# A change to a kernel

A Trainium2 kernel in raw Bass. Each change is traced through the code before it is run; then its result is given, and at the end why.

## The inputs

From the reference program:

~~~python
kernel_name = 'mk_vit_tower_d2_tok_img768_r4_172b73'
~~~

The reference program's inputs, by name, type and shape:

~~~text
x: float32 [128, 3, 64, 64]
L0_tok_ln_gamma: float32 [3840]
L0_tok_ln_beta: float32 [3840]
L0_tok_W: float32 [192, 3840]
L0_tok_b: float32 [192]
L0_attn_w_qkv: float32 [576, 192]
L0_attn_b_qkv: float32 [576]
L0_attn_w_proj: float32 [192, 192]
L0_attn_b_proj: float32 [192]
L0_ffn_gate_w: float32 [192, 4]
L0_ffn_gate_b: float32 [4]
L0_ffn_gate_center: float32 [4]
L0_ffn_w1: float32 [4, 192, 768]
L0_ffn_b1: float32 [4, 768]
L0_ffn_w2: float32 [4, 768, 192]
L0_ffn_b2: float32 [4, 192]
L1_attn_w_key: float32 [512, 192]
L1_attn_w_value: float32 [512, 192]
L1_attn_w_query: float32 [512, 192]
L1_attn_w_gate: float32 [8, 192]
L1_attn_w_out: float32 [192, 512]
L1_ffn_w_fc: float32 [192, 6144]
L1_ffn_w_proj: float32 [6144, 192]
L1_ffn_w_gate: float32 [192, 8]
~~~

## The kernel

This version passes the check below. Parts that the changes do not touch are left out, as marked.

~~~python
from contextlib import ExitStack
import concourse.bass as bass
from concourse import mybir
F32 = mybir.dt.float32
BF16 = mybir.dt.bfloat16
I32 = mybir.dt.int32
I16 = mybir.dt.int16
U32 = mybir.dt.uint32
ALU = mybir.AluOpType
ACT = mybir.ActivationFunctionType
AX = mybir.AxisListType
IMGS, CH, SIDE = 128, 3, 64
PATCH = 16
GRID = SIDE // PATCH
NTOK = GRID * GRID
TOKS = IMGS * NTOK
DIM = 192
# ... lines 18 to 31 left out
TILES0 = (TOKS + E0 * 127) // 128
TILES1 = (2 * TOKS + E1 * 127) // 128
NH1, DK1 = 8, 64
C_ID, C_TRI, C_ONE = 0, 128, 256
# ... lines 36 to 42 left out
C_END = C_SEG + E0 * 16 + E1 * 32
# ... lines 44 to 60 left out
def build(nc, x_strips, x_blocks, tok_w, tok_w_un, tok_gb, tok_b, consts, qkv_w, qkv_b, proj_w, proj_b,
          gate0_w, gate0_b, ffn0_a, ffn0_b, ffn0_2, ffn0_b2, lin_q, lin_kT, lin_vT, lin_oT, lin_gT,
          gate1_w, ffn1_a, ffn1_b, ffn1_2, rows0, rows1, made0, made1, out):
    with ExitStack() as ctx:
# ... lines 65 to 67 left out
        def sem(name):
            if name not in sems:
                sems[name] = ctx.enter_context(nc.semaphore(name))
            return sems[name]
        cst = sb("cst", [128, C_END])
        h = sb("h", [128, NTOK, DIM])
        xn = sb("xn", [128, NTOK, DIM])
        xT0 = sb("xT0", [128, TOKS])
        xT1 = sb("xT1", [128, TOKS])
        arena = sb("arena", [128, 33024])
        stat = sb("stat", [128, 512])
        def view(off, shape, dt=F32, parts=slice(0, 128)):
            words = 1
            for n in shape:
                words *= n
            if dt in (BF16, I16):
                words //= 2
            v = arena[parts, off:off + words]
            if dt != F32:
                v = v.bitcast(dt)
            if len(shape) == 2:
                v = v.rearrange("p (a b) -> p a b", a=shape[0])
            if len(shape) == 3:
                v = v.rearrange("p (a b c) -> p a b c", a=shape[0], b=shape[1])
            if len(shape) == 4:
                v = v.rearrange("p (a b c d) -> p a b c d", a=shape[0], b=shape[1], c=shape[2])
            return v
        ident = cst[:, C_ID:C_ID + 128]
        ones = cst[:, C_ONE:C_ONE + 128]
        mask_a, mask_b = cst[:, C_PA:C_PA + 1], cst[:, C_PB:C_PB + 1]
# ... lines 98 to 115 left out
        rows2 = view(at, [2, 4, 10]); at += 80
        assert at <= 33024
        tok_bc = sb("tok_bc", [128, 2, DIM])
        tok_b_row = sb("tok_b_row", [1, DIM])
        wnat = sb("wnat", [128, 7, DIM])
        wT0 = sb("wT0", [128, 576])
        wT1 = sb("wT1", [K1 + 1, 576])
        wp_bf = sb("wp_bf", [96, 2, DIM], BF16)
        wpT0 = sb("wpT0", [128, DIM], BF16)
        wpT1 = sb("wpT1", [K1 + 3, DIM], BF16)
        proj_b_col = sb("proj_b_col", [96, 2])
        wrow = sb("wrow", [96, 2, 3, 128])
        low = sb("low", [128, 7, DIM])
        identb_sb = sb("identb", [128, 128], BF16)
        pbc = sb("pbc", [128, 2, DIM])
        f0_at = 21504
        F1 = dict(n=1, E=E1, sel=2, tiles=TILES1, rows=K1, w1a=ffn1_a, w1b=ffn1_b, w2=view(0, [E1 * HCH * DIM]),
                  seg=C_SEG + E0 * 16, src=rows1, made=made1)
        F0 = dict(n=0, E=E0, sel=1, tiles=TILES0, rows=K1 + 1, w1a=ffn0_a, w1b=ffn0_b, w2=view(f0_at, [E0 * HCH * DIM]),
                  seg=C_SEG, src=rows0, made=made0)
        b2_all = low.rearrange("p a b -> p (a b)")[:, 512:512 + E0 * DIM]
        up_at = f0_at + E0 * HCH * DIM
        w_up = view(up_at, [6, UPW])
        assert up_at + 6 * UPW <= 33024
        b1_rows = sb("b1_rows", [E0 * HCH, 128])
        b1_all = sb("b1_all", [128, E0 * HCH])
        gate_w0 = [sb("gate0_w0", [128, E0]), sb("gate1_w0", [128, E1])]
        gate_w1 = [sb("gate0_w1", [128, E0]), sb("gate1_w1", [128, E1])]
        gate_c = sb("gate_c", [128, E0])
        gate_neg = [[sb(f"gate{n}_neg{c}", [rows, E]) for c, rows in enumerate((128, K1))] for n, E in enumerate((E0, E1))]
        gate_b = sb("gate_b", [128, E0])
        rt = sb("rt", [128, 1664])
        from_i = sb("from_i", [128, 40], I32)
        to_i = sb("to_i", [128, 40], I32)
        iota_bf = sb("iota_bf", [128, 128], BF16)
        below_bf, ones_bf = sb("below_bf", [128, 128], BF16), sb("ones_bf", [128, 128], BF16)
        te_i = sb("te_i", [1, 4, 40], I32)
        pk = sb("pk", [128, 2, NTOK])
        xnf = xn[:].rearrange("p a b -> p (a b)")
        hT = xnf[:, 2 * HID:4 * HID].rearrange("p (a b) -> p a b", a=2)
# ... lines 156 to 162 stand in the diff
        wkT0 = view(at, [512]); at += 512
        wkT1 = view(at, [512]); at += 512
        wvT0 = view(at, [512]); at += 512
        wvT1 = view(at, [512]); at += 512
        woT = view(at, [4, DIM]); at += 4 * DIM
        wgT0 = view(at, [8]); at += 8
        wgT1 = view(at, [8]); at += 8
        wgx0 = view(at, [8, 16]); at += 128
        wgx1 = view(at, [8, 16]); at += 128
        k0bd = view(at, [4, 32]); at += 128
        v0bd = view(at, [4, 32]); at += 128
        A0 = view(at, [128]); at += 128
        A1 = view(at, [128]); at += 128
        Bo = view(at, [DIM]); at += DIM
        PT = view(at, [TOKS]); at += TOKS
        ltmp = view(at, [64]); at += 64
        first0 = view(at, [NTOK]); at += NTOK
        first1 = view(at, [NTOK]); at += NTOK
        assert at <= f0_at
        def triples_of(eng, tiles, step):
            rounds = (tiles - 9) // 6
            for k in (0, 3):
                step(k, k, 0)
            with eng.Fori(1, 1 + rounds) as j:
                for u in (0, 3):
                    step(6 * j + u, u, j)
            for k in range(6 + 6 * rounds, tiles - 2, 3):
                step(k, k % 6, k // 6)
        def in_first(n, u, buffers):
            return (TILES0 + buffers - 1 - u) // buffers if n else 0
        def result_bank(k, tiles):
            return 0 if isinstance(k, int) and k == tiles - 2 else 7
        def up_bank(u, half):
            return 1 + 2 * (u % 3) + half
        def in_tile(F):
            per = 16 * F["sel"]
            return xT1[:, 512:512 + per * F["tiles"]].bitcast(BF16).rearrange("p (c a k) -> p c a k", c=per, a=2)
        def one_hot(F):
            cols = 16 * F["E"] * F["sel"]
            return rt[:, 512:512 + cols // 2].bitcast(BF16)
# ... lines 203 to 206 left out
        q0 = view(8192, [TOKS]); q1 = view(10240, [TOKS])
# ... lines 208 to 218 left out
        aqT0 = view(10752, [TOKS], BF16); aqT1 = view(11776, [TOKS], BF16)
# ... lines 220 to 236 left out
        def of_row(x, i):
            return x.rearrange("p (b t) -> p b t", t=NTOK)[:, :, 4 * i:4 * i + 4]
# ... lines 239 to 253 left out
        def lg_of(n, E):
            return ps[:, (4, 1)[n], 0:NTOK * E].rearrange("p (t e) -> p t e", e=E)
        def qk_ps(n, parts):
            return ps[parts, QK_BANKS[n % 4], :]
        @block.sync
        def _(sp):
            def weights_in(b):
                if inner(b):
                    sp.dma_start(w_un[:, 3 * b:3 * b + 3, :], tok_w_un[:, 3 * b:3 * b + 3, :]).then_inc(sem(f"w_in{b}"), 16)
                for P in range(2):
                    k = w_chunk(P, b)
                    sp.dma_start(w_sh[:, k:k + 3, :], tok_w[:, k:k + 3, :]).then_inc(sem(f"w_in{b}"), 16)
            def blocks_in(start, end):
                for m in range(start, end):
                    if m >= 4:
                        sp.wait_ge(sem("blk_read"), m - 3)
                    sp.dma_start(blkbuf[:, m % 4], x_blocks[:, 4 * m:4 * m + 4, :]).then_inc(sem(f"blk_in{m % 4}"), 16)
            sp.dma_start(gb[:], tok_gb).then_inc(sem("gb_in"), 16)
            weights_in(-1)
            sp.dma_start(xs[:, 0, 1::2], x_strips[:, 0, 1::2]).then_inc(sem("x0_in1"), 16)
            weights_in(1)
            sp.dma_start(xs[:, 0, 0::2], x_strips[:, 0, 0::2]).then_inc(sem("x0_in0"), 16)
            weights_in(0)
            weights_in(2)
            sp.dma_start(xs[:, 1], x_strips[:, 1]).then_inc(sem("x_in1"), 16)
            blocks_in(0, 4)
            sp.dma_start(xs[:, 3], x_strips[:, 3]).then_inc(sem("x_in3"), 16)
            sp.dma_start(cst[:], consts).then_inc(sem("cst_in"), 16)
            sp.dma_start(tok_b_row[:], tok_b).then_inc(sem("tok_b_in"), 16)
            blocks_in(4, 8)
            sp.dma_start(xs[:, 2], x_strips[:, 2]).then_inc(sem("x_in2"), 16)
            blocks_in(8, 16)
            for tile, part, row, n in QKV_TILES:
                sp.dma_start(wnat[part:part + n, tile, :], qkv_w[row:row + n, :]).then_inc(sem("wnat_in"), 16)
                col = 128 * tile + part
                sp.dma_start(wT1[K1:K1 + 1, col:col + n], qkv_b[:, row:row + n]).then_inc(sem("bias_in"), 16)
            for c in range(2):
                sp.dma_start(wnat[0:96, 5 + c, :], proj_w[96 * c:96 * c + 96, :]).then_inc(sem("wnat_in"), 16)
            for c in range(2):
                sp.dma_start(proj_b_col[:, c:c + 1], proj_b[:, 96 * c:96 * c + 96].rearrange("o a -> a o")).then_inc(sem("bias_in"), 16)
            sp.dma_start(b1_rows[:], ffn0_b[K1:K1 + 1, :].rearrange("o (a b) -> (o a) b", b=128)).then_inc(sem("bias_in"), 16)
            sp.dma_start(gate_w0[0][:], gate0_w[0:128, :]).then_inc(sem("gate_in"), 16)
            sp.dma_start(gate_w1[0][0:K1], gate0_w[128:DIM, :]).then_inc(sem("gate_in"), 16)
            sp.dma_start(gate_b[:], gate0_w[DIM:DIM + 1, :].to_broadcast([128, E0])).then_inc(sem("gate_in"), 16)
# ... lines 298 to 303 stand in the diff
                    sp.dma_start(F["src"].rearrange("(b t) c -> b t c", t=NTOK)[:, 4 * i:4 * i + 4, :],
                                 xn[:, 4 * i:4 * i + 4, :]).then_inc(sem(f"rows_out{F['n']}"), 16)
            def up_weights(F):
                n = F["n"]
                sp.wait_ge(sem(f"tiles_ready{n}"), 1)
                for k in range(F["tiles"]):
                    u = k % 6
                    if k >= 6:
                        sp.wait_ge(sem(f"a_ps{n}"), 2 * (k - 5))
                    e = sp.value_load(te_i[0:1, 0, k:k + 1], min_val=0, max_val=HID * (F["E"] - 1))
                    sp.dma_start(w_up[:, u, 0:HID], F["w1a"][:, bass.ds(e, HID)]).then_inc(sem(f"up_in{u}"), 16)
                    for half in range(2):
                        sp.dma_start(w_up[64 * half:64 * half + 64, u, HID:UPW],
                                     F["w1b"][0:K1, bass.ds(e + half * (HID // 2), HID // 2)]).then_inc(sem(f"up_in{u}"), 16)
            def outputs_in(F):
                n = F["n"]
                for u in range(3):
                    sp.wait_ge(sem(f"y_st{n}{u}"), 16 * ((F["tiles"] + 2 - u) // 3))
                made = F["made"][0:F["sel"] * TOKS, :].rearrange("(b r) c -> b r c", b=IMGS)
                for i in range(4):
                    r = slice(4 * F["sel"] * i, 4 * F["sel"] * (i + 1))
                    sp.dma_start(got[n][:, r, :], made[:, r, :]).then_inc(sem(f"back_{i}"), 16)
# ... lines 326 to 331 stand in the diff
                a, b = e * HCH * DIM, (e + 2) * HCH * DIM
                sp.dma_start(F1["w2"][:, a:b], ffn1_2[:, a:b]).then_inc(sem("ffn_in1"), 16)
            for dst, src in ((wqn, lin_q), (wkT0, lin_kT[0:128]), (wkT1[0:K1], lin_kT[128:DIM]), (wvT0, lin_vT[0:128]),
                             (wvT1[0:K1], lin_vT[128:DIM]), (woT, lin_oT), (wgT0, lin_gT[0:128]), (wgT1[0:K1], lin_gT[128:DIM])):
                sp.dma_start(dst, src).then_inc(sem("lin_in"), 16)
            outputs_in(F0)
            rows_out(F1)
            up_weights(F1)
            outputs_in(F1)
            for i in range(4):
                sp.wait_ge(sem("h_final"), i + 1)
                sp.dma_start(out[:, 4 * i:4 * i + 4, :], h[:, 4 * i:4 * i + 4, :]).then_inc(sem("out_done"), 16)
            sp.wait_ge(sem("out_done"), 64)
        @block.gpsimd
        def _(pool):
            steps = [0]
            def link(ins):
                steps[0] += 1
                ins.then_inc(sem("pool_step"), 1)
                pool.wait_ge(sem("pool_step"), steps[0])
            pool.memset(xT1[K1:128, :], 1.0).then_inc(sem("ones_row"), 1)
            pool.wait_ge(sem("ones_row"), 1)
            link(pool.memset(wnat[96:128, 5:7, :], 0.0))
            for w in gate_w1:
                pool.memset(w[K1:128], 0.0).then_inc(sem("gate_set"), 1)
            pool.memset(wnat[64:128, 4, :], 0.0).then_inc(sem("wnat_set"), 1)
            pool.wait_ge(sem("wnat_set"), 1)
            pool.wait_ge(sem("w_row"), 1)
            for n, (P, b) in enumerate(TRIPLES + [(None, 0), (None, 1)]):
                half = slice(3 * (n % 2), 3 * (n % 2) + 3)
                if n < 8:
                    k = w_chunk(P, b)
                    if n < 2:
                        link(pool.tensor_copy(sum_g[:, half], wg[:, k:k + 3, :]))
                    else:
                        link(pool.tensor_tensor(sum_g[:, half], sum_g[:, half], wg[:, k:k + 3, :], ALU.add))
                if n >= 2:
                    pool.wait_ge(sem("beta_scaled"), n + 1)
                    pool.tensor_tensor(sum_b[:, half], sum_b[:, half], prod[:, half], ALU.add).then_inc(sem("beta_added"), 1)
            pool.wait_ge(sem("beta_added"), 8)
            for s in (sum_g, sum_b):
                link(pool.tensor_tensor(s[:, 0:3, :], s[:, 0:3, :], s[:, 3:6, :], ALU.add))
                link(pool.tensor_tensor(s[:, 0, :], s[:, 0, :], s[:, 1, :], ALU.add))
                pool.tensor_tensor(s[:, 0, :], s[:, 0, :], s[:, 2, :], ALU.add).then_inc(sem("w_sums"), 1)
            pool.wait_ge(sem("o_ps"), 4)
            pool.memset(aqT1[K1:K1 + 3], 1.0).then_inc(sem("ones_row"), 1)
            def exchange(F):
                n, N = F["n"], F["tiles"]
                def load(k):
                    pool.indirect_dma_start(sx[:, k % 6], None, F["src"],
                                            bass.IndirectOffsetOnAxis(from_i[:, k:k + 1], 0)).then_inc(sem(f"sx_in{k % 6}"), 16)
                pool.wait_ge(sem(f"rows_out{n}"), 64)
                pool.wait_ge(sem("places"), 2 * n + 1)
                for k in range(10):
                    if k >= 6:
# ... lines 387 to 396 stand in the diff
            exchange(F0)
            exchange(F1)
        @block.scalar
        def _(act):
            steps = [0]
            def link(ins):
                steps[0] += 1
                ins.then_inc(sem("act_step"), 1)
                act.wait_ge(sem("act_step"), steps[0])
            act.wait_ge(sem("gb_in"), 16)
            for P, b in TRIPLES:
                k = w_chunk(P, b)
                act.wait_ge(sem(f"w_in{b}"), 48 if inner(b) else 32)
                for c in range(k, k + 3):
                    ins = act.activation(wg[:, c, :], w_sh[:, c, :], ACT.Copy, scale=gb[:, c:c + 1])
                ins.then_inc(sem("wg_scaled"), 1)
            for n, (P, b) in enumerate(TRIPLES + [(None, 0), (None, 1)]):
                if n >= 4:
                    act.wait_ge(sem("beta_added"), n - 3)
                for c in range(3):
                    src, col = (w_un[:, 3 * b + c, :], 54 + 3 * b + c) if P is None else (w_sh[:, w_chunk(P, b) + c, :], 30 + w_chunk(P, b) + c)
                    ins = act.activation((prod if n > 1 else sum_b)[:, 3 * (n % 2) + c, :], src, ACT.Copy, scale=gb[:, col:col + 1])
                ins.then_inc(sem("beta_scaled"), 1)
            act.wait_ge(sem("tok_bc_ps"), 1)
            act.activation(tok_bc[:], ps[:, 4:6, 0:DIM], ACT.Copy).then_inc(sem("tok_bc_ready"), 1)
            def norms(stage, i):
                for t in (4 * i + 2, 4 * i + 3):
                    ins = act.activation(xn[:, t, :], h[:, t, :], ACT.Identity, bias=stat[:, 480 + t:481 + t], scale=stat[:, 464 + t:465 + t])
                ins.then_inc(sem("xn_act"), 1)
            def all_norms(n):
                act.wait_ge(sem("near_xn"), 5 + 2 * n)
                for i in range(4):
                    for t in range(4 * i, 4 * i + 4):
                        ins = act.activation(xn[:, t, :], h[:, t, :], ACT.Identity, bias=stat[:, 480 + t:481 + t], scale=stat[:, 464 + t:465 + t])
                    ins.then_inc(sem("xn_act"), 1)
            def first_norms(n):
                act.wait_ge(sem("near_xn"), n + 1)
                norms(0, TOK_ROWS[n])
            def turned(n):
                i = TOK_ROWS[n]
# ... lines 437 to 578 left out
            def hot_rows(F):
                hot = in_tile(F)
                act.wait_ge(sem("hot"), F["n"] + 1)
                act.activation(hot[:, :, 1, :], hot[:, :, 0, :], ACT.Copy, scale=cst[:, C_P:C_P + 1]).then_inc(sem("hot_rows"), 1)
# ... lines 583 to 612 left out
            for t in range(NTOK // 2):
# ... lines 614 to 632 left out
        def _(pe):
# ... lines 634 to 636 left out
            def transposes(i):
# ... lines 638 to 644 left out
                for j in range(4):
                    pe.transpose(ps[:, bank, 128 * j:128 * j + 128], xn[:, 4 * row + j, 0:128], ident)
                for j in range(4):
                    mm = pe.transpose(ps[0:K1, bank + 1, 128 * j:128 * j + 128], xn[:, 4 * row + j, 128:DIM], ident)
                mm.then_inc(sem("xT_ps"), 1)
            def turn_rows(stage, i, ready):
                pe.wait_ge(sem("h_row"), ready)
                if i >= 2:
                    pe.wait_ge(sem("xT0_ready"), 4 * stage + i - 1)
                    pe.wait_ge(sem("xT1_ready"), 4 * stage + i - 1)
                bank = turn_bank(stage, i)
                for j in range(4):
                    pe.transpose(ps[:, bank, 128 * j:128 * j + 128], h[:, 4 * i + j, 0:128], ident)
                for j in range(4):
                    mm = pe.transpose(ps[0:K1, bank + 1, 128 * j:128 * j + 128], h[:, 4 * i + j, 128:DIM], ident)
                mm.then_inc(sem("xT_ps"), 1)
# ... lines 661 to 708 left out
            for n, (name, strip, P) in enumerate((("y0", 1, 1), ("y3", 3, 0), ("m2", 2, 2), ("y1", 1, 0), ("y2", 3, 1))):
# ... lines 710 to 717 left out
                for b in COLS:
                    if n >= 3 and b in (-1, 0):
                        pe.wait_ge(sem("x_less"), 2 * (n - 3) + 1 + (b == 0))
                    if (name, b) == ("m2", 1):
                        pe.wait_ge(sem("cst_in"), 16)
# ... lines 723 to 842 left out
            a0 = aqT0.rearrange("p (b t) -> p b t", t=NTOK)
            a1 = aqT1[0:K1 + 3].rearrange("p (b t) -> p b t", t=NTOK)
            for t in range(NTOK):
# ... lines 846 to 906 left out
                        if there(x):
                            up(k + x, (u + x) % 6, j + (u + x) // 6)
                    e2 = expert_of(k)
                    up_of(2)
                    for x in range(3):
                        rest(u + x)
                    for x in range(3):
                        turn_of(3 + x)
                        if x:
                            e2 = expert_of(k + x)
                        down(k + x, u + x, e2)
                        if x < 2:
                            up_of(3 + x)
                            if isinstance(k, int) and k + 4 == N and x == 0:
                                rest((u + 3) % 6)
                pe.wait_ge(sem(f"tiles_ready{n}"), 1)
                keep_clock(16 if n else 20, 3)
                turn(0, 0, 0)
                turn(1, 1, 0)
                up(0, 0, 0)
                turn(2, 2, 0)
                up(1, 1, 0)
                pe.wait_ge(sem(f"ffn_in{n}"), 16 if n == 0 else 16 * E1 // 2)
                triples_of(pe, N, step)
                if N % 3:
                    down(N - 1, (N - 1) % 6, expert_of(N - 1))
            pe.wait_ge(sem("scalars"), 3)
            keep_clock(18)
            turn_rows(1, 0, 1)
            turn_rows(1, 1, 1)
            logits(F0, 0)
            logits(F0, 1)
            turn_rows(1, 2, 2)
            turn_rows(1, 3, 2)
            logits(F0, 2)
            logits(F0, 3)
            router(F0)
            experts(F0)
            last = TILES0 - 1
# ... lines 946 to 952 stand in the diff
            pe.wait_ge(sem("xT0_ready"), 12)
            pe.wait_ge(sem("xT1_ready"), 12)
            pe.wait_ge(sem("lin_in"), 128)
            pe.wait_ge(sem("lin_set"), 1)
            pe.wait_ge(sem("first_x"), 1)
            for bank, w0, w1 in ((4, wkT0, wkT1), (5, wvT0, wvT1)):
                for c in range(4):
                    o = ps[:, bank, 128 * c:128 * c + NTOK]
                    pe.matmul(o, w0[:, 128 * c:128 * c + 128], first0, start=True, stop=False)
                    mm = pe.matmul(o, w1[:, 128 * c:128 * c + 128], first1, start=False, stop=True)
                mm.then_inc(sem("lin_kv"), 1)
            pe.matmul(ps[:, 6, 0:NTOK], wgx0.rearrange("p a b -> p (a b)"), first0, start=True, stop=False)
            pe.matmul(ps[:, 6, 0:NTOK], wgx1.rearrange("p a b -> p (a b)"), first1, start=False,
                      stop=True).then_inc(sem("lin_kv"), 1)
            pe.wait_ge(sem("lin_bd"), 1)
            for cols, rws, bank in ((slice(0, 128), slice(0, 128), 0), (slice(128, DIM), slice(0, K1), 1)):
                for c in range(4):
                    mm = pe.matmul(ps[rws, bank, 128 * c:128 * c + 32], wqn[:, c, cols], k0bd[:, c, :], start=True, stop=True,
                                   skip_group_check=True)
            mm.then_inc(sem("lin_ab"), 1)
            pe.wait_ge(sem("lin_bd"), 2)
            for c in range(4):
                mm = pe.matmul(ps[32 * c:32 * c + 32, 7, 0:DIM], v0bd[:, c, :], woT[:, c, :], start=True, stop=True)
            mm.then_inc(sem("lin_ab"), 1)
            pe.wait_ge(sem("lin_a"), 1)
            for half in range(2):
                for n in range(2):
                    tb = 2 * half + n
                    pe.matmul(ps[:, 2 + tb, :], A0, xT0[:, 512 * tb:512 * tb + 512], start=True, stop=False)
                for n in range(2):
                    tb, rws = 2 * half + n, slice(64 * n, 64 * n + 64)
                    pe.matmul(ps[:, 2 + tb, :], A1[rws], xT1[rws, 512 * tb:512 * tb + 512], start=False,
                              stop=True).then_inc(sem("lin_s"), 1)
            def out_products(i):
# ... lines 987 to 1007 stand in the diff
            experts(F1)
        @block.vector
        def _(dve):
            steps = [0]
            def link(ins):
                steps[0] += 1
                ins.then_inc(sem("dve_step"), 1)
                dve.wait_ge(sem("dve_step"), steps[0])
            def rsqrt(y, v, a, b):
                link(dve.tensor_scalar(a.bitcast(U32), v.bitcast(U32), 1, None, ALU.logical_shift_right))
                link(dve.tensor_scalar(y.bitcast(I32), a.bitcast(I32), -1.0, float(0x5F3759DF), ALU.mult, ALU.add))
                for _ in range(3):
                    link(dve.scalar_tensor_tensor(a, y, -0.5, y, ALU.mult, ALU.mult))
                    link(dve.tensor_tensor(b, a, v, ALU.mult))
                    link(dve.scalar_tensor_tensor(y, b, 1.5, y, ALU.add, ALU.mult))
            def layer_norm(i):
                st = stat[:, 16:40].rearrange("p (a b) -> p a b", a=4)
                mv = stat[:, 40:48].rearrange("p (a b) -> p a b", a=4)
                for j in range(4):
                    ins = dve.bn_stats(st[:, j], h[:, 4 * i + j, :])
                link(ins)
                for j in range(4):
                    ins = dve.bn_aggr(mv[:, j], st[:, j])
                link(ins)
                ve, a, b = (stat[:, 48 + 4 * n:52 + 4 * n] for n in range(3))
                y = stat[:, 464 + 4 * i:468 + 4 * i]
                link(dve.tensor_scalar(ve, mv[:, :, 1], LN_EPS, None, ALU.add))
                rsqrt(y, ve, a, b)
                dve.scalar_tensor_tensor(stat[:, 480 + 4 * i:484 + 4 * i], mv[:, :, 0], -1.0, y, ALU.mult,
                                         ALU.mult).then_inc(sem("near_xn"), 1)
                for j in range(2):
                    ins = dve.tensor_scalar(xn[:, 4 * i + j, :], h[:, 4 * i + j, :], mv[:, j, 0:1], y[:, j:j + 1],
                                            ALU.subtract, ALU.mult)
                ins.then_inc(sem("xn_ready"), 1)
            st = stat[:, 288:384].rearrange("p (a b) -> p a b", a=NTOK)
            def ln_stats(start, end):
                for t in range(start, end):
                    ins = dve.bn_stats(st[:, t], h[:, t, :])
                return ins
            def layer_norms(ins):
                mv = stat[:, 384:416].rearrange("p (a b) -> p a b", a=NTOK)
# ... lines 1049 to 1051 left out
                for t in range(NTOK):
# ... lines 1053 to 1079 left out
            dve.wait_ge(sem("cst_in"), 16)
# ... lines 1081 to 1111 left out
            def attention_weights():
# ... lines 1113 to 1130 left out
                def each(ap):
                    return ap.unsqueeze(2).to_broadcast([128, 7, DIM])
# ... lines 1133 to 1167 left out
            link(dve.tensor_scalar(above, cst[:, C_TILE:C_TILE + 9], 16.0, cst[:, C_P:C_P + 1], ALU.mult, ALU.is_le))
# ... lines 1169 to 1211 left out
            dve.wait_ge(sem("cst_in"), 16)
            dve.tensor_copy(iota_bf[:], cst[:, C_IOTA128:C_IOTA128 + 128])
            dve.tensor_copy(below_bf[:], cst[:, C_TRI:C_TRI + 128])
            dve.tensor_copy(ones_bf[:], ones)
            link(dve.tensor_scalar(stat[:, 268:270], cst[:, C_TILE:C_TILE + 2], K1 + 1.0, cst[:, C_P:C_P + 1], ALU.add, ALU.is_le))
            dve.tensor_scalar(stat[:, 268:270], stat[:, 268:270], -1.0, None, ALU.mult)
            dve.tensor_scalar(stat[:, 510:512].bitcast(I32), cst[:, C_PA:C_PA + 2], 2139095040.0, None, ALU.mult)
            link(dve.tensor_scalar(stat[:, 248:253], cst[:, C_TILE:C_TILE + 5], 32.0, cst[:, C_P:C_P + 1], ALU.mult, ALU.is_le))
# ... lines 1220 to 1280 left out
            def across(ap, part):
                return ap[:, part_of[part][1]].unsqueeze(2).to_broadcast([128, 96, 16])
# ... lines 1283 to 1361 left out
            for b in range(8):
                dve.wait_ge(sem("p_ps"), b + 1)
                ins = dve.tensor_tensor_reduce(pp[:, 2 * b:2 * b + 2, :], ps[:, b, 0:2 * DIM].rearrange("p (a c) -> p a c", a=2),
                                               pbc[:, 0:1, :].to_broadcast([128, 2, DIM]), 1.0, -3e38, ALU.mult, ALU.max,
# ... lines 1366 to 1372 left out
            for c in range(2):
# ... lines 1374 to 1379 left out
                hs = flat(h[:, 8 * c:8 * c + 8, :])
                dve.scalar_tensor_tensor(hs, half, scale, hs, ALU.mult, ALU.add).then_inc(sem("h_row"), 1)
                dve.wait_ge(sem("h_row"), c + 1)
                ins = ln_stats(4 * c, 4 + 12 * c)
            def choose(oh, p, most, ge, idx, E):
                iota = cst[:, C_IOTA:C_IOTA + E].unsqueeze(1).to_broadcast([128, NTOK, E])
                link(dve.tensor_reduce(most, p, AX.X, ALU.max))
                link(dve.tensor_tensor(ge, p, most.unsqueeze(2).to_broadcast([128, NTOK, E]), ALU.is_ge))
                link(dve.scalar_tensor_tensor(ge, ge, -8.0, iota, ALU.mult, ALU.add))
                link(dve.tensor_reduce(idx, ge, AX.X, ALU.min))
                return dve.scalar_tensor_tensor(oh, iota, 8.0, idx.unsqueeze(2).to_broadcast([128, NTOK, E]),
                                                ALU.subtract, ALU.is_equal)
            def route(F):
# ... lines 1393 to 1400 left out
                link(dve.tensor_tensor(lg, lg_of(n, E), stat[:, 464:480].unsqueeze(2).to_broadcast([128, NTOK, E]), ALU.mult))
                if n == 0:
                    link(dve.tensor_tensor(lg, lg, gate_b[:].unsqueeze(1).to_broadcast([128, NTOK, E]), ALU.add))
# ... lines 1404 to 1414 left out
                link(dve.tensor_tensor_scan(inc, cst[:, F["seg"]:F["seg"] + cols], sums, 0.0, ALU.mult, ALU.add))
# ... lines 1416 to 1423 left out
                link(dve.scalar_tensor_tensor(r3, first.unsqueeze(2).to_broadcast([128, E, per]), 128.0, r3, ALU.mult, ALU.add))
# ... lines 1425 to 1432 left out
                dve.tensor_tensor(hot[:, :, 0, :], cst[:, C_TILE:C_TILE + N].unsqueeze(1).to_broadcast(wide),
                                  tile.unsqueeze(2).to_broadcast(wide), ALU.is_equal).then_inc(sem("hot"), 1)
# ... lines 1435 to 1439 left out
                link(dve.tensor_tensor(tk, cst[0:1, C_TILE:C_TILE + N].unsqueeze(1).to_broadcast([1, E - 1, N]),
                                       first[0:1, 1:E].unsqueeze(2).to_broadcast([1, E - 1, N]), ALU.is_ge))
# ... lines 1442 to 1457 left out
                link(dve.tensor_scalar(dump, cst[:, C_TILE:C_TILE + N], 128.0, cst[:, C_P + 1 + n:C_P + 2 + n], ALU.mult, ALU.add))
# ... lines 1459 to 1465 left out
            def copies(F):
# ... lines 1467 to 1472 left out
                    dve.tensor_copy(sT[64:128, u, 128:256], ps[0:64, 0, 128:256]).then_inc(sem(f"x_out{n}"), 1)
                def result(k, u, j):
                    if n == 0:
                        e = dve.value_load(te_i[0:1, 2, bass.ds(k, 1)], min_val=0, max_val=(E0 - 1) * DIM)
                    dve.wait_ge(sem(f"b_ps{n}"), k + 1)
                    at_least(dve, sem(f"y_st{n}{u % 3}"), 32 * j + 16 * (u // 3))
                    if n == 0:
                        ins = dve.tensor_tensor(yo[:, u % 3], ps[:, result_bank(k, N), 0:DIM], b2_all[:, bass.ds(e, DIM)], ALU.add)
                    else:
                        ins = dve.tensor_copy(yo[:, u % 3], ps[:, result_bank(k, N), 0:DIM])
                    ins.then_inc(sem(f"y_out{n}"), 1)
                def step(k, u, j):
                    for b in range(3):
                        if not isinstance(k, int) or k + 3 + b < N:
                            turned(k + 3 + b, (u + 3 + b) % 6)
                        result(k + b, u + b, j)
                if n == 0:
                    dve.wait_ge(sem("b2_in"), 16)
                dve.wait_ge(sem(f"tiles_ready{n}"), 1)
                dve.wait_ge(sem(f"rows_out{n}"), 64)
                for k in range(3):
                    turned(k, k)
                triples_of(dve, N, step)
                if N % 3:
                    result(N - 1, (N - 1) % 6, (N - 1) // 6)
            layer_norms(ins)
            dve.wait_ge(sem("near_xn"), 5)
            route(F0)
            copies(F0)
            dve.wait_ge(sem("lin_in"), 128)
            dve.memset(k0bd, 0.0)
            dve.memset(v0bd, 0.0)
            dve.tensor_copy(wgx0, wgT0.unsqueeze(2).to_broadcast([128, 8, 16]))
            for w in (wkT1, wvT1, wgx1, first1):
                dve.memset(w[K1:128], 0.0)
            dve.tensor_copy(wgx1[0:K1], wgT1[0:K1].unsqueeze(2).to_broadcast([K1, 8, 16]))
            mean = ltmp[:, 16:20]
            link(dve.tensor_reduce(mean, wqn, AX.X, ALU.add))
            link(dve.tensor_scalar(mean, mean, -1 / DIM, None, ALU.mult))
# ... lines 1512 to 1521 stand in the diff
                for t in range(start, end):
                    ins = dve.tensor_scalar(h[:, t, :], h[:, t, :], stat[:, 448 + t:449 + t], stat[:, 480 + t:481 + t], ALU.mult, ALU.add)
                ins.then_inc(sem("h_plus"), 1)
            dve.wait_ge(sem("xT0_ready"), 12)
            dve.wait_ge(sem("xT1_ready"), 12)
            dve.wait_ge(sem("first_ps"), 1)
            fy, fm = ps[:, 6, 384:400], ps[:, 6, 400:416]
            dve.tensor_tensor(first0, xT0[:, 0::128], fy, ALU.mult)
            for n in range(2):
                r = slice(64 * n, 64 * n + 64)
                def odd(x):
                    return x.rearrange("p (m n j) -> p m n j", m=2, n=2)[:, :, n, :]
                ins = dve.tensor_tensor(odd(first1[0:K1]), odd(xT1[r, 0::128]), odd(fy[r]), ALU.mult)
            link(ins)
            dve.tensor_tensor(first0, first0, fm, ALU.add)
            dve.tensor_tensor(first1[0:K1], first1[0:K1], fm[0:K1], ALU.add).then_inc(sem("first_x"), 1)
            dve.wait_ge(sem("near_xn"), 6)
            plus_normed(8, 12)
            dve.wait_ge(sem("lin_set"), 1)
            for n, bd in enumerate((k0bd, v0bd)):
                dve.wait_ge(sem("lin_kv"), n + 1)
                for half in range(2):
                    r = slice(64 * half, 64 * half + 64)
                    ins = dve.tensor_copy(bd[r, :, 16 * half:16 * half + 16], ps[r, 4 + n, :].rearrange("p (c s) -> p c s", c=4)[:, :, 0:16])
                ins.then_inc(sem("lin_bd"), 1)
            dve.wait_ge(sem("lin_kv"), 3)
            link(dve.tensor_tensor(ltmp[:, 0:16], ps[:, 6, 0:16], cst[:, C_SEL:C_SEL + 16], ALU.mult))
            dve.tensor_reduce(stat[:, 500:501], ltmp[:, 0:16], AX.X, ALU.add).then_inc(sem("gate_logit"), 1)
            plus_normed(12, 16)
            dve.wait_ge(sem("gate_exp"), 1)
            link(dve.tensor_scalar(stat[:, 502:503], stat[:, 501:502], 1.0, None, ALU.add))
            link(dve.reciprocal(stat[:, 503:504], stat[:, 502:503]))
            dve.wait_ge(sem("lin_ab"), 2)
            link(dve.tensor_scalar(Bo, ps[:, 7, 0:DIM], stat[:, 503:504], None, ALU.mult))
            for tb in range(4):
                dve.wait_ge(sem("lin_s"), tb + 1)
                dec = cst[:, C_DEC + 4 * tb:C_DEC + 4 * tb + 4].unsqueeze(2).to_broadcast([128, 4, 128])
                dve.tensor_tensor(PT[:, 512 * tb:512 * tb + 512].rearrange("p (t b) -> p t b", t=4),
                                  ps[:, 2 + tb, :].rearrange("p (t b) -> p t b", t=4), dec, ALU.mult).then_inc(sem("lin_p"), 1)
            dve.wait_ge(sem("h_plus"), 3)
            for b in range(8):
                dve.wait_ge(sem("lin_o"), b + 1)
                for t in range(2 * b, 2 * b + 2):
# ... lines 1565 to 1573 stand in the diff
            copies(F1)
            for i in range(4):
                dve.wait_ge(sem(f"back_{i}"), 32)
                for s in range(2):
                    for t in range(4 * i, 4 * i + 4):
                        ins = dve.scalar_tensor_tensor(h[:, t, :], got[1][:, 2 * t + s, :], pk[:, s, t:t + 1], h[:, t, :], ALU.mult, ALU.add)
                    if s == 0:
                        link(ins)
                ins.then_inc(sem("h_final"), 1)
def constants():
    import numpy as np
    c = np.zeros((128, C_END), np.float32)
    p = np.arange(128)
    c[:, C_ID:C_ID + 128] = np.eye(128)
    c[:, C_TRI:C_TRI + 128] = p[:, None] < p[None, :]
    c[:, C_ONE:C_ONE + 128] = 1
    c[:, C_PA] = p // 16 % 2 == 0
    c[:, C_PB] = p // 16 % 2 == 1
    c[:, C_KE] = (p // 16 % 2 == 0) * HD ** -0.5
    c[:, C_KO] = (p // 16 % 2 == 1) * HD ** -0.5
    s, t = p[:, None] % NTOK, np.arange(NTOK)[None, :]
    c[:, C_DEC:C_DEC + NTOK] = np.where(s < t, 0.1 * 0.95 ** np.maximum(t - 1 - s, 0), 0)
    c[:, C_SEL:C_SEL + NTOK] = s == t
    c[:, C_IOTA:C_IOTA + 8] = np.arange(8)
    c[:, C_TILE:C_TILE + 40] = np.arange(40)
    c[:, C_P] = p
    c[:, C_P + 1] = TOKS + 1 + p
    c[:, C_P + 2] = 2 * TOKS + 1 + p
    c[:, C_IOTA128:C_IOTA128 + 128] = p[None, :]
    seg = np.ones((E0 * 16 + E1 * 32,))
    seg[0:E0 * 16:16] = 0
    seg[E0 * 16::32] = 0
    c[:, C_SEG:] = seg
    return c
def lay_out(inputs):
    import numpy as np
    a = {k: np.asarray(v) for k, v in inputs.items()}
    x = a["x"].reshape(IMGS, CH, NB, BLK, NB, BLK)
    rolled = np.roll(x, 1, axis=2).reshape(IMGS, CH, 4, 2, BLK, NB, BLK)
    d = {"x_strips": rolled.transpose(3, 4, 6, 2, 5, 1, 0).reshape(128, 4, NB, CH * IMGS),
# ... lines 1614 to 1651 left out
def kernel(**inputs):
# ... lines 1653 to 1657 left out
    args["out"] = nc.dram_tensor("out", (IMGS, NTOK, DIM), F32, kind="ExternalOutput").ap()
    for n, tiles in enumerate((TILES0, TILES1)):
        args[f"rows{n}"] = nc.dram_tensor(f"rows{n}", (TOKS, DIM), F32).ap()
        args[f"made{n}"] = nc.dram_tensor(f"made{n}", ((n + 1) * TOKS + 128 * tiles, DIM), F32).ap()
# ... lines 1662 to 1664 left out
~~~

## The check

Each version is built for the chip and then run in the instruction-level simulator with its race detector on. The run must end, and the outputs must be finite and agree with the reference within bounds. A version can fail by a data race, a semaphore race, a deadlock, NaN or inf, wrong values, a read of memory that it has not written, or a refusal by the build. The simulator fills memory that was never written with NaN and refuses most reads of bytes that still belong to an earlier tile.

## Change 1, to the kernel above

~~~diff
--- before.py
+++ after.py
@@ -156,7 +156,7 @@
         sT = xnf[:, 0:1536].rearrange("p (a b) -> p a b", a=6)
         sx = xT0[:, 0:6 * DIM].rearrange("p (a b) -> p a b", a=6)
         yo = xT0[:, 6 * DIM:9 * DIM].rearrange("p (a b) -> p a b", a=3)
-        got = [xn[:], view(0, [2 * NTOK, DIM])]
+        got = [h[:], view(0, [2 * NTOK, DIM])]
         place = xT0[:].bitcast(BF16).rearrange("p (c r) -> p c r", r=128)
         at = E1 * HCH * DIM
         wqn = view(at, [4, DIM]); at += 4 * DIM
@@ -298,6 +298,9 @@
             sp.dma_start(gate_c[:], gate0_b.to_broadcast([128, E0])).then_inc(sem("gate_in"), 16)
             sp.dma_start(gate_w0[1][:], gate1_w[0:128, :]).then_inc(sem("gate_in"), 16)
             sp.dma_start(gate_w1[1][0:K1], gate1_w[128:DIM, :]).then_inc(sem("gate_in"), 16)
+            sp.wait_ge(sem("cst_in"), 16)
+            sp.dma_start(made0[TOKS:TOKS + 128 * TILES0, :].rearrange("(k p) c -> p k c", p=128),
+                         cst[:, C_ID:C_ID + DIM].unsqueeze(1).to_broadcast([128, TILES0, DIM])).then_inc(sem("made_set"), 16)
             def rows_out(F):
                 for i in range(4):
                     sp.wait_ge(sem("xn_act"), 4 * (1 + F["n"]) + i + 1)
@@ -326,6 +329,10 @@
             sp.wait_ge(sem("wTr_ready"), 4)
             sp.dma_start(F0["w2"], ffn0_2).then_inc(sem("ffn_in0"), 16)
             sp.dma_start(b2_all, ffn0_b2.to_broadcast([128, E0 * DIM])).then_inc(sem("b2_in"), 16)
+            for c in range(2):
+                sp.wait_ge(sem("h_row"), c + 1)
+                sp.dma_start(made0[0:TOKS, :].rearrange("(b t) c -> b t c", t=NTOK)[:, 8 * c:8 * c + 8, :],
+                             h[:, 8 * c:8 * c + 8, :]).then_inc(sem("made_set"), 16)
             rows_out(F0)
             up_weights(F0)
             for e in range(0, E1, 2):
@@ -387,10 +394,12 @@
                         pool.wait_ge(sem(f"x_ps{n}"), k - 5)
                     load(k)
                 pool.wait_ge(sem("places"), 2 * n + 2)
+                if n == 0:
+                    pool.wait_ge(sem("made_set"), 48)
                 for k in range(N):
                     pool.wait_ge(sem(f"y_out{n}"), k + 1)
                     pool.indirect_dma_start(F["made"], bass.IndirectOffsetOnAxis(to_i[:, k:k + 1], 0), yo[:, k % 3],
-                                            None).then_inc(sem(f"y_st{n}{k % 3}"), 16)
+                                            None, compute_op=(ALU.add, ALU.bypass)[n]).then_inc(sem(f"y_st{n}{k % 3}"), 16)
                     if k + 10 < N:
                         pool.wait_ge(sem(f"x_ps{n}"), k + 5)
                         load(k + 10)
@@ -946,7 +955,8 @@
             pe.wait_ge(sem(f"y_st0{last % 3}"), 16 * (last // 3 + 1))
             keep_clock(16)
             for i in range(4):
-                turn_rows(2, i, 3 + i)
+                pe.wait_ge(sem(f"back_{i}"), 16)
+                turn_rows(2, i, 2)
             keep_clock(48)
             pe.wait_ge(sem("near_xn"), 6)
             pe.matmul(ps[:, 6, 384:416], ones[0:1, :], stat[0:1, 464:496], start=True, stop=True).then_inc(sem("first_ps"), 1)
@@ -987,21 +997,21 @@
                 pe.wait_ge(sem("lin_p"), i + 1)
                 for t in range(4 * i, 4 * i + 4):
                     if t >= 6 and t % 2 == 0:
-                        pe.wait_ge(sem("h_row"), 6 + t // 2 - 2)
+                        pe.wait_ge(sem("h_row"), 2 + t // 2 - 2)
                     mm = pe.matmul(lin_ps(t), PT[:, 128 * t:128 * t + 128], Bo, start=True, stop=True)
                     if t % 2:
                         mm.then_inc(sem("lin_o"), 1)
             out_products(0)
             out_products(1)
-            turn_rows(3, 0, 8)
+            turn_rows(3, 0, 4)
             out_products(2)
             pe.wait_ge(sem("lin_p"), 4)
-            turn_rows(3, 1, 10)
+            turn_rows(3, 1, 6)
             logits(F1, 0)
             out_products(3)
-            turn_rows(3, 2, 12)
+            turn_rows(3, 2, 8)
             logits(F1, 1)
-            turn_rows(3, 3, 14)
+            turn_rows(3, 3, 10)
             logits(F1, 2)
             logits(F1, 3)
             router(F1)
@@ -1512,10 +1522,6 @@
             dve.tensor_tensor(wqn, wqn, mean.unsqueeze(2).to_broadcast([128, 4, DIM]), ALU.add).then_inc(sem("lin_set"), 1)
             for i in range(4):
                 dve.wait_ge(sem(f"back_{i}"), 16)
-                hs = h[:, 4 * i:4 * i + 4, :].rearrange("p a b -> p (a b)")
-                dve.tensor_tensor(hs, hs, xnf[:, 768 * i:768 * i + 768], ALU.add).then_inc(sem("h_row"), 1)
-            for i in range(4):
-                dve.wait_ge(sem("h_row"), 3 + i)
                 ins = ln_stats(4 * i, 4 * i + 4)
             layer_norms(ins)
             def plus_normed(start, end):
@@ -1565,9 +1571,9 @@
                     ins = dve.scalar_tensor_tensor(h[:, t, :], lin_ps(t), stat[:, 464 + t:465 + t], h[:, t, :], ALU.mult, ALU.add)
                 ins.then_inc(sem("h_row"), 1)
                 if b:
-                    dve.wait_ge(sem("h_row"), 6 + b)
+                    dve.wait_ge(sem("h_row"), 2 + b)
                     ln_stats(2 * b - 2, 2 * b)
-            dve.wait_ge(sem("h_row"), 14)
+            dve.wait_ge(sem("h_row"), 10)
             layer_norms(ln_stats(14, 16))
             dve.wait_ge(sem("near_xn"), 7)
             route(F1)
~~~

### Trace

1. The diff, in order.
 - `got[0]` moves from `xn[:]` to `h[:]`.
 - SP waits `cst_in` and fills the spare rows of `made0` from `cst` columns 0 to 191 (`made_set` +16).
 - SP waits `h_row` 1 and 2 and copies `h` into `made0[0:TOKS]` in two halves (`made_set` +32).
 - Pool waits `made_set` 48 and scatters with `compute_op` add for n=0, bypass for n=1.
 - PE waits `back_i` before `turn_rows(2, i, 2)`.
 - The later PE `h_row` thresholds each drop by 4.
 - DVE loses the four adds `hs + xnf`, with their `h_row` increments and the waits `3 + i`.
 - The last DVE thresholds drop by 4.

2. The filling of spare rows. The destination is `made0[TOKS:TOKS + 128 * TILES0, :]` viewed "(k p) c -> p k c", giving 128 x TILES0 x 192. The tensor is allocated with `(n + 1) * TOKS + 128 * tiles` rows, so for n=0 the slice ends on the last row. The source is `cst[:, 0:192]`: identity plus 64 columns of the triangle, all finite and within `C_END`. A zero step on a source is a legal broadcast by the Trainium skill's DMA rules. SP waits `cst_in` 16, so the bytes are there. The partition is dim 0 on the SBUF side. It is legal, and every spare row becomes finite.

3. The copy of `h` into `made0`. DVE writes `h[:, 8c:8c+8, :]` with `...then_inc(sem("h_row"), 1)` for c=0 and 1. SP waits 1, then 2, and copies the same halves. Row b*16+t is addressed by "(b t) c", and the load back uses "(b r) c" with `b=IMGS`, r of 16; the same row numbering. Could the SP waits block something those `h_row` increments need? The projection, bias and gate inputs are all issued above, `ffn_in0` and `b2_in` just above, and `rows_out(F0)` comes after `h` in any case, through `xn_act`. Nothing printed makes DVE's second half depend on a later SP transfer.

4. The count of `made_set`: three transfers, 16 each, total 48, and the only wait is 48. The Trainium skill warns that intermediate values on a shared semaphore prove nothing; the full total does prove all three landed. Pool takes this wait before the first scatter, so initialisation precedes accumulation.

5. Could accumulating scatters lose each other's additions? Tiles k, k+1 and k+2 can be in flight at once, since `yo` has 3 slots. The Trainium skill says an accumulate beside another access of the same bytes loses writes, and that a repeated index in one DMA loses addends. F0 has `sel=1`: each token occupies one slot in one tile, so each real row is named once overall. Spare slots get `dump`, made from 128 times the tile number plus a per-partition constant, a different row for each slot. The exact assembly of `to_i` is in left-out lines; the unchanged plain scatters use those same indices, and any two tiles in flight at once naming one row would have been unordered writes there too. The addressed rows are disjoint, so the added read of the destination meets only the initial copy.

6. Is the operation legal? The Trainium skill ties accumulation during DMA to SWDGE, and this one is issued on `pool`. Both sides are float32, so nothing is cast. For n=1 the operation is `ALU.bypass`, a plain write, and `made1` needs no initial contents. The exact signature of the builder call cannot be settled from the page.

7. Values: formerly h + made, with made = down product + `b2_all`. Now made0 = h + (down product + `b2_all`), loaded into `h`. Both are one float32 addition of the same operands.

8. `h` is now overwritten by DMA in `outputs_in(F0)`. Who still reads the old contents?
 - The copies into `made0`: `made_set` 48, then scatter, `y_st0*`, then SP's wait for all three `y_st0{u}` totals.
 - ACT `all_norms(0)`: `xn_act` is waited on by `rows_out(F0)` on SP itself.
 - DVE `ln_stats`: finished before `near_xn` 5, which ACT waits for.
 - PE `turn_rows(1, ...)`: `xT_ps`, evacuation, `logits`, `route`, `places`, Pool, `y_st0*`.
 Each reader is chained ahead of the new write.

9. What did `xn` lose? It holds `hT` and `sT` during experts(F0), and formerly the DMA landed there. The next printed writer is ACT `all_norms(1)`, after `near_xn` 6. DVE raises that after the four `back_i` waits, and those follow every `y_st0`, hence every `b_ps0` and the down products reading `hT`. The chain still orders them without the removed add.

10. PE side. `turn_rows(2, i, 2)` now rests on `back_i` 16. For i=0, `h[:, 0:4]` is exactly the slice transferred under `back_0`; for i=3, `h[:, 12:16]` under `back_3`. `back_i` also implies DVE's `result` reads of PSUM are over, via `y_out` and `y_st`. So reusing turn banks cannot collide with those reads. The old `h_row` 3 also implied DVE's `k0bd` and `wqn` preparation, but PE waits `lin_set` separately before touching it. The second increments of `back_i` come in outputs_in(F1), long after both first waits.

11. DVE side. `ln_stats(4i, 4i+4)` follows `back_i` 16 directly. `plus_normed` writes `h` rows only after `xT0_ready` and `xT1_ready` 12, hence after PE's transposes. The other share of that addition sits in left-out lines; it was not touched.

12. `h_row` arithmetic: 2 after the projection, then eight linear-attention increments, total 10. At b, DVE waits `2 + b`: for b=1 that is 3, meaning pair 0 is complete, and it reads rows 0 to 1. For b=7 it waits 9 and reads rows 12 to 13; then 10 for rows 14 to 15. PE: `turn_rows(3, 0, 4)` needs pairs 0 and 1, rows 0 to 3; 6, 8 and 10 match rows up to 7, 11 and 15. In `out_products`, t=6 waits 2+3-2=3 and t=14 waits 7; formerly 7 and 11, each less 4. No threshold exceeds 10. An `h_row` wait in a left-out line cannot be examined.

13. Deadlock over `out_products`: at t=14 it needs 7 `h_row`, that is, five pairs, whose `lin_o` come from products up to t=9, issued earlier. It closes.

14. Forecast: the riskiest new access is the accumulating scatter onto `made0`, closed by `pool.wait_ge(sem("made_set"), 48)` and by one slot per token. The DMA over `h` is closed by SP's `y_st0` waits. No printed line leads to a failure; residual doubt lies in the builder's call and hidden lines. A pass is expected.

Verdict before the run: it passes the check (chance of passing: 80 in 100).

### Result

The version passed the check. It also gave the right result on a Trainium2 chip.

## Why change 1 passed

A near version produced NaN or inf:

~~~text
NonfiniteError: made0 has 98304 nan elements, 100%
~~~

From that version to this one:

~~~diff
--- before.py
+++ after.py
@@ -157,5 +157,5 @@
         sx = xT0[:, 0:6 * DIM].rearrange("p (a b) -> p a b", a=6)
         yo = xT0[:, 6 * DIM:9 * DIM].rearrange("p (a b) -> p a b", a=3)
-        got = [xn[:], view(0, [2 * NTOK, DIM])]
+        got = [h[:], view(0, [2 * NTOK, DIM])]
         place = xT0[:].bitcast(BF16).rearrange("p (c r) -> p c r", r=128)
         at = E1 * HCH * DIM
@@ -299,4 +299,7 @@
             sp.dma_start(gate_w0[1][:], gate1_w[0:128, :]).then_inc(sem("gate_in"), 16)
             sp.dma_start(gate_w1[1][0:K1], gate1_w[128:DIM, :]).then_inc(sem("gate_in"), 16)
+            sp.wait_ge(sem("cst_in"), 16)
+            sp.dma_start(made0[TOKS:TOKS + 128 * TILES0, :].rearrange("(k p) c -> p k c", p=128),
+                         cst[:, C_ID:C_ID + DIM].unsqueeze(1).to_broadcast([128, TILES0, DIM])).then_inc(sem("made_set"), 16)
             def rows_out(F):
                 for i in range(4):
@@ -327,4 +330,8 @@
             sp.dma_start(F0["w2"], ffn0_2).then_inc(sem("ffn_in0"), 16)
             sp.dma_start(b2_all, ffn0_b2.to_broadcast([128, E0 * DIM])).then_inc(sem("b2_in"), 16)
+            for c in range(2):
+                sp.wait_ge(sem("h_row"), c + 1)
+                sp.dma_start(made0[0:TOKS, :].rearrange("(b t) c -> b t c", t=NTOK)[:, 8 * c:8 * c + 8, :],
+                             h[:, 8 * c:8 * c + 8, :]).then_inc(sem("made_set"), 16)
             rows_out(F0)
             up_weights(F0)
@@ -388,8 +395,10 @@
                     load(k)
                 pool.wait_ge(sem("places"), 2 * n + 2)
+                if n == 0:
+                    pool.wait_ge(sem("made_set"), 48)
                 for k in range(N):
                     pool.wait_ge(sem(f"y_out{n}"), k + 1)
                     pool.indirect_dma_start(F["made"], bass.IndirectOffsetOnAxis(to_i[:, k:k + 1], 0), yo[:, k % 3],
-                                            None, compute_op=ALU.add).then_inc(sem(f"y_st{n}{k % 3}"), 16)
+                                            None, compute_op=(ALU.add, ALU.bypass)[n]).then_inc(sem(f"y_st{n}{k % 3}"), 16)
                     if k + 10 < N:
                         pool.wait_ge(sem(f"x_ps{n}"), k + 5)
@@ -947,5 +956,6 @@
             keep_clock(16)
             for i in range(4):
-                turn_rows(2, i, 3 + i)
+                pe.wait_ge(sem(f"back_{i}"), 16)
+                turn_rows(2, i, 2)
             keep_clock(48)
             pe.wait_ge(sem("near_xn"), 6)
@@ -988,5 +998,5 @@
                 for t in range(4 * i, 4 * i + 4):
                     if t >= 6 and t % 2 == 0:
-                        pe.wait_ge(sem("h_row"), 6 + t // 2 - 2)
+                        pe.wait_ge(sem("h_row"), 2 + t // 2 - 2)
                     mm = pe.matmul(lin_ps(t), PT[:, 128 * t:128 * t + 128], Bo, start=True, stop=True)
                     if t % 2:
@@ -994,13 +1004,13 @@
             out_products(0)
             out_products(1)
-            turn_rows(3, 0, 8)
+            turn_rows(3, 0, 4)
             out_products(2)
             pe.wait_ge(sem("lin_p"), 4)
-            turn_rows(3, 1, 10)
+            turn_rows(3, 1, 6)
             logits(F1, 0)
             out_products(3)
-            turn_rows(3, 2, 12)
+            turn_rows(3, 2, 8)
             logits(F1, 1)
-            turn_rows(3, 3, 14)
+            turn_rows(3, 3, 10)
             logits(F1, 2)
             logits(F1, 3)
@@ -1513,8 +1523,4 @@
             for i in range(4):
                 dve.wait_ge(sem(f"back_{i}"), 16)
-                hs = h[:, 4 * i:4 * i + 4, :].rearrange("p a b -> p (a b)")
-                dve.tensor_tensor(hs, hs, xnf[:, 768 * i:768 * i + 768], ALU.add).then_inc(sem("h_row"), 1)
-            for i in range(4):
-                dve.wait_ge(sem("h_row"), 3 + i)
                 ins = ln_stats(4 * i, 4 * i + 4)
             layer_norms(ins)
@@ -1566,7 +1572,7 @@
                 ins.then_inc(sem("h_row"), 1)
                 if b:
-                    dve.wait_ge(sem("h_row"), 6 + b)
+                    dve.wait_ge(sem("h_row"), 2 + b)
                     ln_stats(2 * b - 2, 2 * b)
-            dve.wait_ge(sem("h_row"), 14)
+            dve.wait_ge(sem("h_row"), 10)
             layer_norms(ln_stats(14, 16))
             dve.wait_ge(sem("near_xn"), 7)
~~~

The easiest break is the base that the accumulating scatter reads. The Trainium skill says an accumulate reads its destination and writes it later, so `made0` must hold finite, landed data before the first scatter.

Three transfers supply it: one fills rows from `TOKS` on out of `cst`, two copy the halves of `h` after `h_row` 1 and 2. Each adds 16 to `made_set`, and `pool.wait_ge(sem("made_set"), 48)` is met only by the full total. Since `made0` now starts as `h`, the load into `got = [h[:], ...]` replaces DVE's add.

The near version used `compute_op=ALU.add` with no filling, no `made_set` wait, and both layers accumulating. Its message counts 98304 elements of `made0`, all NaN. That is 128 x 4 x 192, the size of one slice that `outputs_in(F0)` loads, so the load back is the likely place of the report. NaN from unwritten memory plus any addend stays NaN. The passing version fills the base and gives layer 1 `ALU.bypass`, so `made1` needs none.

The removed adds took four `h_row` increments with them, and the printed later thresholds fall by four: last value 10, from 2 + 8. PE now waits `back_i` 16 before transposing the rows that transfer brings.

The trace in hindsight. The forecast was right. Step 4 decided it, with steps 2 and 3: every row of `made0` is written, and only 48 lets Pool begin. Step 6 closed layer 1 through `ALU.bypass`. Step 12's counts recompute correctly: 3 and 7 in `out_products`, 4, 6, 8, 10 in `turn_rows`, 9 at b=7.

Step 9 has one false number: the printed `all_norms(n)` waits `near_xn` at `5 + 2 * n`, so `all_norms(1)` comes after 7, not 6. Its conclusion stands, because DVE raises 7 later than 6, and so also after the four `back_i` waits.

Step 5 leaned on left-out lines for `to_i`, step 8 on hidden lines of `layer_norms`, and step 11 on the unseen share of the h addition. The pass settles, for these inputs, the builder's acceptance of `compute_op`. The chip result was also right.

To carry over. When a plain indirect store becomes an accumulating one, check that every destination row is written first, that the first accumulate waits for the full semaphore total of all those writes, and that waits counting a removed instruction's increments are lowered to match.
